# A change to a kernel

A Trainium2 kernel in raw Bass. Each change is traced through the code before it is run; then its result is given, and at the end why.

## The inputs

From the reference program:

~~~python
kernel_name = 'mk_sandwich_d1_jaxref_r4_a33b64'
~~~

The reference program's inputs, by name, type and shape:

~~~text
L0_attn_x: float32 [2, 1024, 512]
L0_attn_Wq: float32 [512, 512]
L0_attn_Wk: float32 [512, 512]
L0_attn_Wv: float32 [512, 512]
L0_attn_Wb: float32 [512, 16]
L0_attn_Wo: float32 [512, 512]
L0_attn_conv_q: float32 [4]
L0_attn_conv_k: float32 [4]
L0_attn_conv_v: float32 [4]
L0_attn_onorm_w: float32 [32]
L0_ffn_router_w: float32 [32, 512]
L0_ffn_e_bias: float32 [32]
L0_ffn_W_gate: float32 [32, 512, 256]
L0_ffn_W_up: float32 [32, 512, 256]
L0_ffn_W_down: float32 [32, 256, 512]
L0_ffn_shared_gate: float32 [512, 512]
L0_ffn_shared_up: float32 [512, 512]
L0_ffn_shared_down: float32 [512, 512]
~~~

## The kernel

This version passes the check below. Parts that the changes do not touch are left out, as marked.

~~~python
from contextlib import ExitStack
import concourse.bass as bass
from concourse import mybir
F32 = mybir.dt.float32
BF16 = mybir.dt.bfloat16
I32 = mybir.dt.int32
U32 = mybir.dt.uint32
ALU = mybir.AluOpType
ACT = mybir.ActivationFunctionType
AX_X = mybir.AxisListType.X
P = 128
B, SEQ, D = 2, 1024, 512
H, DK = 16, 32
TT = 128
STEPS = SEQ // TT
KT = D // P
CT = H * DK // P
HT = P // DK
CH = 32
HB = CH // 2
J = TT // CH
COLS = B * TT
I8 = CT * B
G = I8 * J
TAPS = 4
HALO = TAPS - 1
NE, EI = 32, 256
NG, EG = 8, 4
TOPG, TOPK = 3, 4
SCALE = 2.5
NT = B * STEPS
NTOK = B * SEQ
CAP = -(-5 * NTOK // (4 * NE))
# ... lines 34 to 45 stand in the diff
    if section in "BG":
        return body
    if section == "O":
        return body - 1
    if section in "WH" or (section == "E" and body < STEPS + 2):
        return body - 2
    return body - 3
def pieces_of(body):
    done = dict.fromkeys("BRXHOGPWEFVY", 0)
    slots = []
    for letters in FILLS.get(body, FILL):
        slot = []
        for c in letters:
            if 0 <= step_of(body, c) < STEPS and not (body == STEPS + 1 and c == "E"):
                slot.append((c, step_of(body, c), done[c]))
                done[c] += 1
        slots.append(slot)
# ... lines 63 to 90 left out
def step_part(nc, ctx, dram, shared):
    def sb(name, shape, dt=F32):
        return ctx.enter_context(nc.sbuf_tensor(name, shape, dt))
    def sem(name):
        return ctx.enter_context(nc.semaphore(name))
    (x, Wq, Wk, Wv, Wb, Wo, conv_q, conv_k, conv_v, onorm_w, router_w, e_bias,
     s_gate, s_up, s_down, x2_d, h_d, acc_d, side_d, beta_d) = dram
    wring, ident, eps_ln, iota_e = shared["wring"], shared["ident"], shared["eps_ln"], shared["iota_e"]
    before, ones, slots_i, spare, tile_1, token = (shared[n] for n in ("before", "ones", "slots_i", "spare", "tile_1", "token"))
    route_m, route_w, route_k = shared["route_m"], shared["route_w"], shared["route_k"]
    wqkv = wring[:, :].rearrange("p (s k n) -> p s k n", s=3, k=KT)
    wb = sb("wb", [P, KT, H])
    wb_h = sb("wb_h", [P, KT, H])
    wo = sb("wo", [P, CT, D])
    wr = sb("wr", [P, KT, 4 * NE])
    sg_w = sb("sg_w", [P, KT, FF])
    su_w = sb("su_w", [P, KT, FF])
    sd_w = sb("sd_w", [P, FT, D])
    taps = sb("taps", [P, 3, TAPS])
    onw = sb("onw", [P, 1])
    ebias = sb("ebias", [P, NE])
# ... lines 112 to 115 left out
    iota_g = sb("iota_g", [P, NG])
# ... lines 117 to 124 left out
    cv = sb("cv", [P, 3, I8, TT])
# ... lines 126 to 137 left out
    first_cols = sig[:, 2, 0:HB * HB].rearrange("p (c j) -> p c j", c=HB)
    mid_cols = sig[:, 2, HB * HB:2 * HB * HB].rearrange("p (c j) -> p c j", c=HB)
    inv_pad = sb("inv_pad", [P, 2, HB * (CH + 1)])
    inv = inv_pad[:, :, :].rearrange("p a r -> p (a r)")[:, 0:CH * CH].rearrange("p (j k) -> p j k", k=CH)
    inv_diag = inv_pad[:, :, 0:HB * CH].rearrange("p a (j k) -> p a j k", k=CH)[:, :, :, 0:HB]
# ... lines 143 to 148 left out
    o_ch = sb("o_ch", [P, I8, TT])
    o_r = sb("o_r", [P, I8 * TT])
    x2 = sb("x2", [P, B, D])
    h = sb("h", [P, B, D])
# ... lines 153 to 171 stand in the diff
    consts = sem("consts")
    consts_go = sem("consts_go")
    first_go = sem("first_go")
    first_consts = sem("first_consts")
    proj_in = [sem(f"proj_in{n}") for n in range(3)]
    weights_in = sem("weights_in")
    small_in = sem("small_in")
    wo_scaled = sem("wo_scaled")
# ... lines 180 to 208 left out
    o_done = sem("o_done")
# ... lines 210 to 218 left out
    gate_sig = sem("gate_sig")
    hid_ready = sem("hid_ready")
    acc_ready = sem("acc_ready")
    acc_out = sem("acc_out")
# ... lines 223 to 229 stand in the diff
        return slice(DK * n, DK * n + DK)
    block = ctx.enter_context(nc.Block())
# ... lines 232 to 251 stand in the diff
            sp.dma_start(x_in[:, :, :], x.rearrange("b (t p) d -> t p b d", p=TT)[s]).then_inc(x_loaded, 16)
        def load_residual(s):
            sp.dma_start(x_res[:, :, :], x.rearrange("b (t p) d -> t p b d", p=TT)[s]).then_inc(xres_loaded, 16)
        def rows(s):
            sp.wait_ge(h_ready, s + 1)
            sp.dma_start(x2_d.rearrange("(b t p) d -> t p b d", p=TT, b=B)[s], x2[:, :, :]).then_inc(rows_out, 16)
            sp.dma_start(h_d[0:NTOK, :].rearrange("(b t p) d -> t p b d", p=TT, b=B)[s], h[:, :, :]).then_inc(rows_out, 16)
# ... lines 259 to 264 stand in the diff
        def move_beta(s):
            sp.wait_ge(beta_ready, s + 1)
            if s > 0:
                sp.wait_ge(beta_in, 16 * s)
            sp.dma_start(beta_d[:, :], b16[:, :]).then_inc(beta_out, 16)
            sp.wait_ge(beta_out, 16 * (s + 1))
# ... lines 271 to 277 stand in the diff
            if s + 2 < STEPS:
                load_x(s + 2)
            if s == 1:
                load_residual(0)
# ... lines 282 to 295 left out
    def _(pool):
# ... lines 297 to 308 left out
        g.iota(iota_g[:, :], pattern=[[1, NG]], base=0, channel_multiplier=0, allow_small_or_imprecise_dtypes=True)
        g.iota(iota_e[:, :], pattern=[[1, NE]], base=0, channel_multiplier=0, allow_small_or_imprecise_dtypes=True)
        g.memset(before[:, :], 1.0)
        g.memset(ones[:, :], 1.0)
        g.iota(slots_i[:, :], pattern=[[1, CAP]], base=0, channel_multiplier=0, allow_small_or_imprecise_dtypes=True)
        g.iota(spare[:, :], pattern=[[0, 1]], base=NTOK + P, channel_multiplier=1, allow_small_or_imprecise_dtypes=True)
        g.iota(tile_1[:, :], pattern=[[1, NT]], base=1, channel_multiplier=0, allow_small_or_imprecise_dtypes=True)
        g.iota(token[:, :], pattern=[[0, 1]], base=0, channel_multiplier=1, allow_small_or_imprecise_dtypes=True)
# ... lines 317 to 322 left out
            pool.wait_ge(consts_go, made[0])
        for n in range(HT):
            alone(g.memset(headsm[quad(n), quad(n)], 1.0 / DK))
            alone(g.affine_select(out=upto[quad(n), :], in_=upto[quad(n), :], compare_op=ALU.is_ge, fill=0.0,
# ... lines 327 to 333 stand in the diff
    @block.tensor
    def _(pe):
        te = nc.tensor
        def turn_x(s):
            pe.wait_ge(xn_ready, s + 1)
            for n in range(2):
                ring.wait_free(pe, "X", s, n)
                bank = ring.bank("X", s, n)
                for k in range(2):
                    for b in range(B):
                        kt = 2 * n + k
# ... lines 345 to 351 stand in the diff
                pe.wait_ge(o_out, J * (s - 1))
            for kt in range(KT):
                m = te.matmul(ps_c[1][0:H, COLS:2 * COLS], wb_h[:, kt, :], xnT[:, kt, :], start=(kt == 0), stop=(kt == KT - 1))
            m.then_inc(beta_done, 1)
        def project(s, n, c):
            w, half = (1, 0, 2)[n // 2], n % 2
            if c == 0:
                pe.wait_ge(xnT_ready, 2 * (s + 1))
                pe.wait_ge(proj_in[w], 16)
                ring.wait_free(pe, "P", s, n)
            bank = ring.bank("P", s, n)
            ct = 2 * half + c
            for kt in range(KT):
                m = te.matmul(bank[:, c * COLS:(c + 1) * COLS], wqkv[:, w, kt, ct * P:(ct + 1) * P], xnT[:, kt, :],
# ... lines 366 to 378 left out
        def core(s, fill):
            kq, gram_q = kqs[s % 2], 1 + s % 2
            for j in range(J):
# ... lines 382 to 384 left out
                if J * s + j > 0:
                    pe.wait_ge(state_ready, J * s + j)
# ... lines 387 to 392 left out
                if j == 0:
                    pe.wait_ge(beta_ready, min(s + 2, STEPS))
                    if s >= 2:
                        pe.wait_ge(score_ready, s - 1)
                    pe.wait_ge(inv_ready, s + 1)
                if J * s + j > 0:
                    pe.wait_ge(o_out, J * s + j)
                pe.wait_ge(resid_ready, J * s + j + 1)
# ... lines 401 to 405 left out
                pe.wait_ge(unew_ready, J * s + j + 1)
# ... lines 407 to 426 left out
        def out_proj(s, b, ct):
            if ct == 0:
                pe.wait_ge(on_ready, s + 1)
                pe.wait_ge(wo_scaled, 1)
                ring.wait_free(pe, "W", s, b)
            bank = ring.bank("W", s, b)
            m = te.matmul(bank[:, :], o_ch[:, ct * B + b, :], wo[:, ct, :], start=(ct == 0), stop=(ct == CT - 1))
            if ct == CT - 1:
                m.then_inc(ring.full("W", s, b), 1)
        def turn_h(s):
            pe.wait_ge(h_ready, s + 1)
            for n in range(2):
                ring.wait_free(pe, "H", s, n)
                bank = ring.bank("H", s, n)
                for k in range(2):
                    for b in range(B):
                        kt = 2 * n + k
# ... lines 444 to 449 stand in the diff
            for b in range(B):
                for kt in range(KT):
                    m = te.matmul(ps_c[1][:, b * P:(b + 1) * P], hT[:, kt, b * TT:(b + 1) * TT], wr[:, kt, :], start=(kt == 0), stop=(kt == KT - 1))
            m.then_inc(score_done, 1)
        def shared_up(s, section, a, q):
            half, w = "EF".index(section), (sg_w, su_w)[a]
            if q == 0:
                pe.wait_ge(weights_in, 16 * 4)
# ... lines 458 to 512 left out
    def _(act):
        sc_e = nc.scalar
        class Steps:
            count = 0
        def link(ins):
            Steps.count += 1
            ins.then_inc(act_step, 1)
            act.wait_ge(act_step, Steps.count)
# ... lines 521 to 523 left out
        def rstd(n, s):
            act.wait_ge(stats_ready[n], s + 1)
            link(sc_e.activation(rs[:, n, :], mv[:, n, :, 1], ACT.Ln, bias=eps_ln[:, 0:1]))
            sc_e.activation(rs[:, n, :], rs[:, n, :], ACT.Exp, scale=-0.5).then_inc(rs_ready[n], 1)
        def sigmoid(dst, src, done=None):
# ... lines 529 to 531 left out
        def release(*job):
            act.sem_inc(ring.free(*job), 1)
        def take_x(s):
            for n in range(2):
# ... lines 536 to 538 left out
                act.sem_inc(xnT_ready, 1)
        def take_beta(s):
# ... lines 541 to 545 left out
            sc_e.activation(b16[:, :], b16[:, :], ACT.Exp, scale=-1.0).then_inc(beta_ready, 1)
        def take_projection(s, n):
            a, half = n // 2, n % 2
            w = (1, 0, 2)[a]
            if s > 0 and half == 0:
                act.wait_ge(halo_done, 3 * (s - 1) + a + 1)
                if w == 2:
                    act.wait_ge(v_turned, s)
                else:
                    act.wait_ge(kq_ready, 2 * s)
            ring.wait_full(act, "P", s, n)
            bank = ring.bank("P", s, n)[:, :].rearrange("p (i t) -> p i t", t=TT)
            sc_e.activation(pre[:, w, 4 * half:4 * half + 4, HALO:], bank, ACT.Copy)
            link(sc_e.activation(cv[:, w, 4 * half:4 * half + 4, :], bank, ACT.Copy, scale=taps[:, w, TAPS - 1:TAPS]))
            release("P", s, n)
            if half == 1:
                act.sem_inc(pre_ready[w], 1)
        def silu_factor(s, w):
            act.wait_ge(conv_done[w], s + 1)
            slot = (1, 0, 2)[w]
            sigmoid(sig[:, slot, :], cv[:, w, :, :].rearrange("p i t -> p (i t)")).then_inc(sig_ready[w], 1)
        def square_q(s):
            act.wait_ge(kq_ready, 2 * (s + 1))
            sc_e.activation(q_sq[:, :].rearrange("p (g c) -> p g c", c=CH), kqs[s % 2][:, :, 1, :], ACT.Square).then_inc(qsq_ready, 1)
        def key_norms(s):
            act.wait_ge(ksum_ready, s + 1)
            link(sc_e.activation(knorm[:, :], ksum[:, :], ACT.Ln))
            sc_e.activation(knorm[:, :], knorm[:, :], ACT.Exp, scale=0.5).then_inc(knorm_ready, 1)
        def take_new(s, j):
            act.wait_ge(solved, J * s + j + 1)
            sc_e.activation(unew[:, :, :], ps_c[(j + 1) % 2][:, 0:256].rearrange("p (i d) -> p i d", d=DK), ACT.Copy).then_inc(unew_ready, 1)
        def take_output(s, j):
            act.wait_ge(o_done, J * s + j + 1)
            link(sc_e.activation(o_ch[:, :, j * CH:(j + 1) * CH], ps_c[j % 2][:, :].rearrange("p (i a c) -> p i a c", a=2, c=CH)[:, :, 1, :], ACT.Copy))
            act.sem_inc(o_out, 1)
        def square_output():
            sc_e.activation(o_r[:, :], o_ch[:, :, :].rearrange("p i t -> p (i t)"), ACT.Square).then_inc(osq_ready, 1)
        def output_norm(s):
            ring.wait_full(act, "O", s, 1)
            for half in range(2):
                part = o_r[:, half * 512:(half + 1) * 512]
                ring.wait_full(act, "O", s, half)
                link(sc_e.activation(part, ring.bank("O", s, half)[:, :], ACT.Ln, bias=eps_rms[:, 0:1]))
                release("O", s, half)
                link(sc_e.activation(part, part, ACT.Exp, scale=-0.5))
            act.sem_inc(onorm_ready, 1)
        def take_h(s):
            for n in range(2):
                ring.wait_full(act, "H", s, n)
                link(sc_e.activation(hT[:, 2 * n:2 * n + 2, :], ring.bank("H", s, n)[:, :].rearrange("p (k c) -> p k c", k=2), ACT.Copy))
                release("H", s, n)
# ... lines 597 to 607 stand in the diff
                act.wait_ge(rows_out, 32 * s)
            for b in range(B):
                link(sc_e.activation(x2[:, b, :], ring.bank("W", s, b)[:, :], ACT.Identity, bias=shift[:, 1, b:b + 1], scale=rs[:, 1, b:b + 1]))
                release("W", s, b)
            act.sem_inc(y_scaled, 1)
        def scale_h(s):
            act.wait_ge(shift_ready[2], s + 1)
            for b in range(B):
                last = sc_e.activation(h[:, b, :], x2[:, b, :], ACT.Identity, bias=shift[:, 2, b:b + 1], scale=rs[:, 2, b:b + 1])
# ... lines 617 to 621 left out
        def take_shared(s, b):
# ... lines 623 to 625 left out
            ring.wait_full(act, "VY"[b], s, 0)
            link(sc_e.activation(acc_sb[:, b, :], ring.bank("VY"[b], s, 0)[:, :], ACT.Copy))
            release("VY"[b], s, 0)
            if b == B - 1:
                act.sem_inc(acc_ready, 1)
        sc_e.preload_act_table_set("natural_log_exp_and_others")
        act.wait_ge(first_consts, 1)
# ... lines 633 to 645 stand in the diff
        for n in range(BANKS["P"]):
            take_projection(1, n)
        end_steps()
        def body(s):
            core, last, old = s - 1, s - 2, s - 3
            new = s < STEPS
            nxt = s + 1 < STEPS
            if new:
# ... lines 654 to 656 left out
            if old >= 0:
                take_scores(old)
            take_new(core, 0)
            if new:
                silu_factor(s, 1)
                silu_factor(s, 0)
            take_output(core, 0)
            if last >= 0:
                rstd(1, last)
                scale_y(last)
            if nxt:
                take_projection(s + 1, 0)
# ... lines 669 to 678 stand in the diff
            if old >= 0:
                gate_factor(old, 1)
            if new:
                key_norms(s)
            take_new(core, 2)
            if nxt:
                take_projection(s + 1, 2)
            if last >= 0:
                take_h(last)
            if nxt:
                take_projection(s + 1, 3)
                take_projection(s + 1, 4)
            take_output(core, 2)
            square_q(core)
            if s + 2 < STEPS:
                rstd(0, s + 2)
            if old >= 0:
# ... lines 696 to 724 left out
    def _(dve):
        v = nc.vector
        class Steps:
            count = 0
        def link(ins):
            Steps.count += 1
            ins.then_inc(dve_step, 1)
            dve.wait_ge(dve_step, Steps.count)
# ... lines 733 to 744 left out
        def first_moments(s):
            dve.wait_ge(x_loaded, 16 * (s + 1))
            moments(0, s, [x_in[:, b, :] for b in range(B)])
        def first_scale(s):
            dve.wait_ge(rs_ready[0], s + 1)
            for b in range(B):
                last = v.tensor_scalar(x_in[:, b, :], x_in[:, b, :], mv[:, 0, b, 0:1], rs[:, 0, b:b + 1], ALU.subtract, ALU.mult)
            last.then_inc(xn_ready, 1)
        def first_norm(s):
            first_moments(s)
            first_scale(s)
        def conv(a, w, s):
            conv_begin(w, s)
            conv_end(w, s)
# ... lines 759 to 761 left out
        def conv_begin(w, s):
            dve.wait_ge(pre_ready[w], s + 1)
            tap(w, 0)
        def conv_end(w, s):
            tap(w, 1)
            tap(w, 2)
            dve.sem_inc(conv_done[w], 1)
            link(v.tensor_copy(pre[:, w, :, 0:HALO], pre[:, w, :, TT:TT + HALO]))
            dve.sem_inc(halo_done, 1)
        def silu_kq(a, w, s):
            slot = (1, 0, 2)[w]
            dve.wait_ge(sig_ready[w], s + 1)
            link(v.tensor_tensor(kqs[s % 2][:, :, a, :], flat(cv[:, w, :, :]).rearrange("p (g c) -> p g c", c=CH), sig[:, slot, :].rearrange("p (g c) -> p g c", c=CH), ALU.mult))
            dve.sem_inc(kq_ready, 1)
# ... lines 776 to 778 left out
        def turn_v(s):
            link(v.transpose(v_toks[s % 2][:, :, :], flat(cv[:, 2, :, :]).rearrange("p (g c) -> p g c", c=CH)))
            dve.sem_inc(v_turned, 1)
        def turn_k(s):
            link(v.transpose(k_tok[:, :, :], kqs[s % 2][:, :, 0, :]))
        def masks(s, j):
            ring.wait_full(dve, "G", s, j)
            bank = ring.bank("G", s, j)[:, :].rearrange("p (i a c) -> p a i c", i=I8, a=2)
            both = grams[:, 0:2 + s % 2:1 + s % 2, :, :].rearrange("p a (i j) c -> p j a i c", j=J)[:, j]
            link(v.tensor_tensor(both, bank, upto[:, :].rearrange("p (a i c) -> p a i c", i=1, a=1).to_broadcast([P, 2, I8, CH]), ALU.mult))
            dve.sem_inc(ring.free("G", s, j), 1)
        def problems():
            link(v.transpose(inv, grams[:, 0, :, :].rearrange("p g c -> p c g")))
        def row_weights(s):
            link(v.tensor_scalar(ksum[:, :].rearrange("p (c o) -> p c o", o=1), inv_ones, L2_EPS, None, ALU.add))
            dve.sem_inc(ksum_ready, 1)
            link(v.reciprocal(weight[:, :], ksum[:, :]))
            dve.wait_ge(beta_in, 16 * (s + 1))
            link(v.scalar_tensor_tensor(out=weight[:, :], in0=weight[:, :], scalar=-1.0, in1=beta[:, :], op0=ALU.mult, op1=ALU.mult))
            dve.sem_inc(weight_done, 1)
            halves = weight[:, :].rearrange("p (a j o) -> p a j o", a=2, o=1)
            link(v.tensor_tensor(inv_diag, inv_diag, halves.to_broadcast([P, 2, HB, HB]), ALU.mult))
            link(v.memset(inv_ones, 1.0))
# ... lines 802 to 809 left out
        def inverse_diagonal(columns):
            for j in columns:
                n = HB - 1 - j
                t = prod[:, 0:2 * n * j].rearrange("p (a i k) -> p a i k", a=2, k=j)
                link(v.tensor_tensor(t, inv_diag[:, :, j + 1:HB, j:j + 1].to_broadcast([P, 2, n, j]),
                                     inv_diag[:, :, j:j + 1, 0:j].to_broadcast([P, 2, n, j]), ALU.mult))
                link(v.tensor_tensor(inv_diag[:, :, j + 1:HB, 0:j], inv_diag[:, :, j + 1:HB, 0:j], t, ALU.add))
# ... lines 817 to 829 left out
        def inverse_by_token():
            link(v.transpose(invT[:, :, :].rearrange("p g c -> p c g"), inv))
            dve.sem_inc(inv_ready, 1)
        def hidden_gate(s, half):
            gate = "EF"[half], s, 0
            out = sh_h[:, 2 * half:2 * half + 2, :].rearrange("p f c -> p (f c)")
            dve.wait_ge(gate_sig, 2 * s + half + 1)
            link(v.tensor_tensor(out, ring.bank(*gate)[:, :], out, ALU.mult))
            dve.sem_inc(ring.free(*gate), 1)
        def hidden_up(s, half):
            up = "EF"[half], s, 1
            out = sh_h[:, 2 * half:2 * half + 2, :].rearrange("p f c -> p (f c)")
            ring.wait_full(dve, *up)
            link(v.tensor_tensor(out, ring.bank(*up)[:, :], out, ALU.mult))
            dve.sem_inc(ring.free(*up), 1)
            if half == 1:
                dve.sem_inc(hid_ready, 1)
        def residual(s, j):
            dve.wait_ge(ks_done, J * s + j + 1)
            link(v.transpose(resid[:, :, :], ps_c[j % 2][:, :].rearrange("p (i a c) -> p i a c", a=2, c=CH)[:, :, 0, :]))
            v.tensor_tensor(resid[:, :, :], resid[:, :, :], v_toks[s % 2][:, :, :].rearrange("p (i j) d -> p j i d", j=J)[:, j], ALU.subtract).then_inc(resid_ready, 1)
        def next_state(s, j):
            now, new = state[j % 2], state[(j + 1) % 2]
            dve.wait_ge(ds_done, J * s + j + 1)
            v.tensor_tensor(new[:, :, :], now[:, :, :], ps_c[(j + 1) % 2][:, 0:256].rearrange("p (i d) -> p i d", d=DK), ALU.add).then_inc(state_ready, 1)
        def output_sums(s):
            dve.wait_ge(qsq_ready, s + 1)
            dve.wait_ge(osq_ready, s + 1)
            v.scalar_tensor_tensor(out=o_r[:, :], in0=q_sq[:, :], scalar=RMS_EPS * DK * DK, in1=o_r[:, :], op0=ALU.mult, op1=ALU.add).then_inc(sums_ready, 1)
        def scale_output(s):
            dve.wait_ge(onorm_ready, s + 1)
            v.tensor_tensor(flat(o_ch[:, :, :]), flat(o_ch[:, :, :]), o_r[:, :], ALU.mult).then_inc(on_ready, 1)
# ... lines 862 to 865 left out
        def mean_shift(n, s):
            dve.wait_ge(rs_ready[n], s + 1)
            v.scalar_tensor_tensor(out=shift[:, n, :], in0=mv[:, n, :, 0], scalar=-1.0, in1=rs[:, n, :], op0=ALU.mult, op1=ALU.mult).then_inc(shift_ready[n], 1)
        def rows_residual(s):
            dve.wait_ge(y_scaled, s + 1)
# ... lines 871 to 939 stand in the diff
            below_times_first(n)
        first_norm(2)
        scale_v(0)
# ... lines 943 to 963 stand in the diff
                rows_moments(last)
            if new:
                conv_begin(2, s)
            if last >= 0:
                mean_shift(1, last)
            residual(core, 1)
            if new:
                conv_end(2, s)
            if last >= 0:
# ... lines 973 to 991 stand in the diff
            if new:
# ... lines 993 to 999 stand in the diff
            if new:
                scale_v(s)
                inverse_diagonal(range(8, HB - 1))
                column_weights()
# ... lines 1004 to 1014 stand in the diff
            output_sums(core)
            if new:
                below_times_first(1)
            if s + 2 < STEPS:
# ... lines 1019 to 1043 stand in the diff
def expert_part(nc, ctx, dram, shared):
    def sb(name, shape, dt=F32):
        return ctx.enter_context(nc.sbuf_tensor(name, shape, dt))
    def sem(name):
        return ctx.enter_context(nc.semaphore(name))
    W_gate, W_up, W_down, x2_d, h_d, acc_d, side_d, out = dram
    wring, ident, eps, iota_e = shared["wring"], shared["ident"], shared["eps_ln"], shared["iota_e"]
    before, ones, slots_i, spare, tile_1, token = (shared[n] for n in ("before", "ones", "slots_i", "spare", "tile_1", "token"))
    route_m, route_w, route_k = shared["route_m"], shared["route_w"], shared["route_k"]
# ... lines 1053 to 1069 left out
    rest = sb("rest", [P, NT, NE])
# ... lines 1071 to 1148 left out
    def since(eng, semaphore, e, count, each=1):
        if not (isinstance(e, int) and count <= 0):
            eng.wait_ge(semaphore, each * count)
# ... lines 1152 to 1184 left out
    def _(pool):
# ... lines 1186 to 1190 left out
        g.tensor_tensor(fact[:, :, :, 3, :], pick_of[:, :, :, :],
                        tile_1[:, :].rearrange("p (t a b) -> p t a b", a=1, b=1).to_broadcast([P, NT, TOPK, NE]), ALU.mult).then_inc(tile_facts, 1)
        def gather(e, q):
# ... lines 1194 to 1196 left out
            pool.sem_inc(pool_passed, 1)
            g.indirect_dma_start(out=xg[q % XG][0:CAP, :], out_offset=None, in_=h_d[:, :],
                                 in_offset=bass.IndirectOffsetOnAxis(ap=gidx[q % XG][0:CAP, 0:1], axis=0)).then_inc(gathered[q % XG], 16)
        def scatter(e, q):
# ... lines 1201 to 1209 left out
            pool.sem_inc(pool_passed, 1)
            g.indirect_dma_start(out=rows[:, :], out_offset=bass.IndirectOffsetOnAxis(ap=sidx[q % 4][0:CAP, 0:1], axis=0),
                                 in_=ys[q % 4][0:CAP, :], in_offset=None, compute_op=ALU.add).then_inc(done, 16)
# ... lines 1213 to 1222 left out
        for n in range(STEPS):
            pool.wait_ge(side_in[n], 16)
            g.dma_start(tile_in[n], acc_t[n], accum_op=ALU.add).then_inc(z_in[n], 16)
        for n in range(STEPS):
            pool.wait_ge(z_norm, n + 1)
            pool.wait_ge(r_in, 16)
            g.tensor_tensor(tile_in[n][:, 1, :], tile_in[n][:, 1, :], r_all[:, 2 * n + 1, :], ALU.add).then_inc(z_second, 1)
    @block.tensor
    def _(pe):
        te = nc.tensor
        masks = route_m[:, :, :, :].rearrange("p b t e -> p (b t e)")
# ... lines 1234 to 1279 left out
    def _(act):
        sc_e = nc.scalar
        def rows(e, q):
            act.wait_ge(turned, e + 1)
            since(act, gu_done, e, e - 1)
            sc_e.activation(xgT[q % 2][:, :, 0:CAP], ps_x[q % 2][:, :].rearrange("p (k c) -> p k c", k=KT)[:, :, 0:CAP], ACT.Copy).then_inc(xgT_ready, 1)
        def gate(e, q):
            act.wait_ge(gu_done, e + 1)
            s = sg[q % 2][:, :, :]
            sc_e.activation(s, ps_g[q % 2][:, 0:2 * P].rearrange("p (i c) -> p i c", i=2)[:, :, 0:CAP], ACT.Exp, scale=-1.0).then_inc(act_chain, 1)
            act.wait_ge(act_chain, 1)
            sc_e.activation(s, s, ACT.Ln, bias=1.0).then_inc(act_chain, 1)
            act.wait_ge(act_chain, 2)
            act.sem_clear(act_chain)
            sc_e.activation(s, s, ACT.Exp, scale=-1.0).then_inc(sg_ready, 1)
# ... lines 1295 to 1300 left out
        sc_e.activation(fact[:, :, :, 4, :], pick_of[:, :, :, :], ACT.Copy, scale=token[:, 0:1]).then_inc(token_facts, 1)
# ... lines 1302 to 1304 left out
        def z_inverse(r, q):
            act.wait_ge(z_stats, ZQ * r + q + 1)
            sc_e.activation(z_rs[q][:, :], z_mv[q][:, :, 1], ACT.Ln, bias=eps[:, 0:1]).then_inc(act_chain, 1)
            act.wait_ge(act_chain, 1)
            act.sem_clear(act_chain)
            sc_e.activation(z_rs[q][:, :], z_rs[q][:, :], ACT.Exp, scale=-0.5).then_inc(z_rstd, 1)
# ... lines 1311 to 1321 left out
    def _(dve):
        v = nc.vector
        class Steps:
            count = 0
        def link(ins):
            Steps.count += 1
            ins.then_inc(dve_chain, 1)
            dve.wait_ge(dve_chain, Steps.count)
# ... lines 1330 to 1336 left out
        v.tensor_tensor(pick_of[:, :, :, :], picks.rearrange("p t (k o) -> p t k o", o=1).to_broadcast([P, NT, TOPK, NE]),
                        iota_e[:, :].rearrange("p (a b e) -> p a b e", a=1, b=1).to_broadcast([P, NT, TOPK, NE]), ALU.is_equal).then_inc(picks_ready, 1)
# ... lines 1339 to 1347 left out
        for n in range(3):
            last = v.tensor_tensor(fact[:, :, :, n, :], pick_of[:, :, :, :], over_picks(w_part[:, n]), ALU.mult)
        last.then_inc(facts_ready, 1)
        for n in range(NT // QT):
            part = slice(n * QT, (n + 1) * QT)
            v.tensor_tensor(at_slot[:, part, :, :], slot[:, part, :].rearrange("p t (k o) -> p t k o", o=1).to_broadcast([P, QT, TOPK, CAP]),
                            slots_i[:, :].rearrange("p (a b c) -> p a b c", a=1, b=1).to_broadcast([P, QT, TOPK, CAP]), ALU.is_equal).then_inc(slots_ready, 1)
# ... lines 1355 to 1357 left out
        link(v.scalar_tensor_tensor(out=row_f[0:CAP, :], in0=t_[:, 3, :], scalar=float(P), in1=t_[:, 4, :], op0=ALU.mult, op1=ALU.add))
        link(v.tensor_scalar(tmp_f[0:CAP, :], t_[:, 3, :], 0.0, None, ALU.is_equal))
        link(v.scalar_tensor_tensor(out=row_f[0:CAP, :], in0=tmp_f[0:CAP, :], scalar=spare[0:CAP, 0:1], in1=row_f[0:CAP, :], op0=ALU.mult, op1=ALU.add))
        v.tensor_scalar(row_i[0:CAP, :], row_f[0:CAP, :], float(-P), None, ALU.add).then_inc(rows_ready, 1)
# ... lines 1362 to 1364 left out
        def gate(e, q):
# ... lines 1366 to 1368 left out
            v.tensor_tensor(hid[q % 2][:, :, :], gates[:, 0], sg[q % 2][:, :, :], ALU.mult).then_inc(gated, 1)
            dve.wait_ge(gated, e + 1)
            v.tensor_tensor(hid[q % 2][:, :, :], gates[:, 1], hid[q % 2][:, :, :], ALU.mult).then_inc(hid_ready, 1)
        def weigh(e, q):
# ... lines 1373 to 1375 left out
            v.tensor_scalar(ys[q % 4][0:CAP, :], ps_y[q % 2][0:CAP, :], slot_w[0:CAP, bass.ds(e, 1)], None, ALU.mult).then_inc(ys_ready, 1)
# ... lines 1377 to 1394 left out
        def z_bias(r, q):
            dve.wait_ge(z_rstd, ZQ * r + q + 1)
            v.scalar_tensor_tensor(out=z_shift[q][:, :], in0=z_mv[q][:, :, 0], scalar=-1.0, in1=z_rs[q][:, :], op0=ALU.mult, op1=ALU.mult).then_inc(z_shifts, 1)
        def z_add(r, q):
# ... lines 1399 to 1401 left out
            v.tensor_tensor(tile_in[n][:, 0, :], tile_in[n][:, 0, :], r_all[:, 2 * n, :], ALU.add).then_inc(z_first, 1)
# ... lines 1403 to 1409 left out
def delta_moe_layer(nc, x, Wq, Wk, Wv, Wb, Wo, conv_q, conv_k, conv_v, onorm_w, router_w, e_bias,
# ... lines 1411 to 1416 left out
    with ExitStack() as both:
        def sb(name, shape, dt=F32):
            return both.enter_context(nc.sbuf_tensor(name, shape, dt))
        shared = dict(
            wring=sb("wring", [P, 2 * 3 * 1024]),
            route_m=sb("route_m", [P, B, STEPS, NE], BF16),
            route_w=sb("route_w", [P, B, STEPS, NE]),
            route_k=sb("route_k", [P, B, STEPS, TOPK]),
            ident=sb("ident", [P, P]),
            eps_ln=sb("eps_ln", [P, 1]),
            iota_e=sb("iota_e", [P, NE]),
            before=sb("before", [P, P], BF16),
# ... lines 1429 to 1442 left out
def kernel(**inputs):
# ... lines 1444 to 1449 left out
    for name in _INS:
# ... lines 1451 to 1453 left out
        args.append(nc.dram_tensor(f"in_{name}", a.shape, _mybir.dt.from_np(a.dtype), kind="ExternalInput").ap())
# ... lines 1455 to 1458 left out
~~~

## The check

Each version is built for the chip and then run in the instruction-level simulator with its race detector on. The run must end, and the outputs must be finite and agree with the reference within bounds. A version can fail by a data race, a semaphore race, a deadlock, NaN or inf, wrong values, a read of memory that it has not written, or a refusal by the build. The simulator fills memory that was never written with NaN and refuses most reads of bytes that still belong to an earlier tile.

## Change 1, to the kernel above

~~~diff
--- before.py
+++ after.py
@@ -34,12 +34,13 @@
 FF = 512
 FT = FF // P
 LN_EPS, L2_EPS, RMS_EPS = 1e-5, 1e-6, 1e-5
-SMALL = 1 + 1 + HT + 3 + 4
+SMALL = 1 + HT + 4
 RING = 6
 PIECES = dict(X=1, H=1, O=1, G=4, P=12, W=8, E=8, F=8, V=4, Y=4)
 BANKS = dict(X=2, H=2, O=2, G=4, P=6, W=2, E=2, F=2, V=1, Y=1)
 FILL = ["BXRWW", "WWW", "WWW", "PP", "GPP", "GFF", "GFF", "GFF", "FFPP", "HPP", "PP", "VVVV", "YYYY", "PP", "", "EEEEOEEEE"]
-FILLS = {0: ["BGGGGXPPPPPPPPPPPP"], STEPS + 1: ["RWWWWWWWWFFFFFFFFVVVVYYYYH"], STEPS + 2: ["REEEEEEEEFFFFFFFFVVVVYYYY"]}
+FILLS = {0: ["BGGGGXPPPPPPPPPPPP"],
+         STEPS: ["RWW", "WW", "WW", "WW", "FFF", "F", "F", "FF", "FH", "VV", "V", "VY", "YYY", "EE", "E", "EEOEEE"], STEPS + 1: ["RWWWWWWWWFFFFFFFFVVVVYYYYH"], STEPS + 2: ["REEEEEEEEFFFFFFFFVVVVYYYY"]}
 def step_of(body, section):
     if section in "XP":
         return body + 1
@@ -153,19 +154,26 @@
     hT = sb("hT", [P, KT, COLS])
     sh_h = sb("sh_h", [P, FT, COLS])
     acc_sb = sb("acc_sb", [P, B, D])
-    score = sb("score", [P, B, NE])
-    sc = sb("sc", [P, B, NE])
-    grp = sb("grp", [P, 4, B, NG, 2])
-    gs = sb("gs", [P, B, NG])
-    top = sb("top", [P, B, 2, 8])
-    topi = sb("topi", [P, B, 2, 8], U32)
-    topf = sb("topf", [P, B, 2, 8])
-    gmask = sb("gmask", [P, B, NG])
-    masked = sb("masked", [P, B, NE])
-    picked = sb("picked", [P, B, NE])
-    weigh = sb("weigh", [P, B, NE])
-    wsum = sb("wsum", [P, B])
-    hot = sb("hot", [P, B * TOPK * NE])
+    score = sb("score", [P, STEPS, B, NE])
+    ROUTED = 2
+    MT = ROUTED * B
+    room = [0]
+    def work(width):
+        at = room[0]
+        room[0] += MT * width
+        return cv[:, :, :, :].rearrange("p w i t -> p (w i t)")[:, at:at + MT * width]
+    sc = work(NE).rearrange("p (m e) -> p m e", e=NE)
+    grp = work(4 * NG * 2).rearrange("p (a m g n) -> p a m g n", a=4, m=MT, n=2)
+    gs = work(NG).rearrange("p (m g) -> p m g", g=NG)
+    top = work(16).rearrange("p (m a k) -> p m a k", a=2, k=8)
+    topf = work(16).rearrange("p (m a k) -> p m a k", a=2, k=8)
+    gmask = work(NG).rearrange("p (m g) -> p m g", g=NG)
+    masked = work(NE).rearrange("p (m e) -> p m e", e=NE)
+    picked = work(NE).rearrange("p (m e) -> p m e", e=NE)
+    weigh = work(NE).rearrange("p (m e) -> p m e", e=NE)
+    wsum = work(1)
+    hot = work(TOPK * NE)
+    topi = sb("topi", [P, MT, 2, 8], U32)
     banks = [ctx.enter_context(nc.psum_tensor(f"bank{n}", [P, 512], F32)) for n in range(8)]
     ring = Ring(banks[:RING], [sem(f"filled{n}") for n in range(RING)], [sem(f"freed{n}") for n in range(RING)])
     ps_c = banks[6:8]
@@ -223,7 +231,8 @@
     side_zero = sem("side_zero")
     score_done = sem("score_done")
     score_ready = sem("score_ready")
-    score_used = sem("score_used")
+    taps_in = sem("taps_in")
+    wb_in = sem("wb_in")
     dve_step = sem("dve_step")
     act_step = sem("act_step")
     def quad(n):
@@ -232,20 +241,17 @@
     @block.sync
     def _(sp):
         sp.dma_start(x_in[:, :, :], x[:, 0:TT, :].rearrange("b p d -> p b d")).then_inc(x_loaded, 16)
-        small = [(wb[:, :, :], Wb.rearrange("(k p) n -> p k n", p=P)),
-                 (ebias[:, :], e_bias.rearrange("(o n) -> o n", o=1).to_broadcast([P, NE]))]
+        sp.dma_start(wqkv[:, 1, :, :], Wk.rearrange("(k p) n -> p k n", p=P)).then_inc(proj_in[1], 16)
+        for n, w in ((1, conv_k), (0, conv_q), (2, conv_v)):
+            sp.dma_start(taps[:, n, :], w.rearrange("(o n) -> o n", o=1).to_broadcast([P, TAPS])).then_inc(taps_in, 16)
+        for n, w in ((0, Wq), (2, Wv)):
+            sp.dma_start(wqkv[:, n, :, :], w.rearrange("(k p) n -> p k n", p=P)).then_inc(proj_in[n], 16)
+        sp.dma_start(wb[:, :, :], Wb.rearrange("(k p) n -> p k n", p=P)).then_inc(wb_in, 16)
+        small = [(ebias[:, :], e_bias.rearrange("(o n) -> o n", o=1).to_broadcast([P, NE]))]
         for n in range(HT):
             small.append((onw[quad(n), :], onorm_w.rearrange("(n o) -> n o", o=1)))
-        for n, w in enumerate((conv_q, conv_k, conv_v)):
-            small.append((taps[:, n, :], w.rearrange("(o n) -> o n", o=1).to_broadcast([P, TAPS])))
         for n in range(4):
             small.append((wr[:, :, NE * n:NE * n + NE], router_w.rearrange("(k p) e -> p k e", p=P)))
-        for dst, src in small:
-            sp.dma_start(dst, src).then_inc(small_in, 16)
-        for n, w in ((1, Wk), (0, Wq), (2, Wv)):
-            sp.dma_start(wqkv[:, n, :, :], w.rearrange("(k p) n -> p k n", p=P)).then_inc(proj_in[n], 16)
-        for dst, src in ((wo, Wo), (sg_w, s_gate), (su_w, s_up), (sd_w, s_down)):
-            sp.dma_start(dst[:, :, :], src.rearrange("(k p) n -> p k n", p=P)).then_inc(weights_in, 16)
         assert len(small) == SMALL
         def load_x(s):
             sp.wait_ge(xnT_ready, 2 * s)
@@ -259,6 +265,11 @@
         def shared_out(s):
             sp.wait_ge(acc_ready, s + 1)
             sp.dma_start(acc_d[0:NTOK, :].rearrange("(b t p) d -> t p b d", p=TT, b=B)[s], acc_sb[:, :, :]).then_inc(acc_out, 16)
+        load_x(1)
+        for dst, src in ((wo, Wo), (sg_w, s_gate), (su_w, s_up), (sd_w, s_down)):
+            sp.dma_start(dst[:, :, :], src.rearrange("(k p) n -> p k n", p=P)).then_inc(weights_in, 16)
+        for dst, src in small:
+            sp.dma_start(dst, src).then_inc(small_in, 16)
         sp.wait_ge(consts, 1)
         sp.dma_start(h_d[NTOK:NTOK + CAP, :], acc_sb[0:CAP, 0, :]).then_inc(acc_out, 16)
         sp.dma_start(acc_d[NTOK:NTOK + CAP, :], acc_sb[0:CAP, 0, :]).then_inc(acc_out, 16)
@@ -271,7 +282,6 @@
             if s > 0:
                 sp.wait_ge(weight_done, s)
             sp.dma_start(beta[:, :], beta_d.rearrange("h (g c) -> (h g) c", c=CH)).then_inc(beta_in, 16)
-        load_x(1)
         for s in range(STEPS + 3):
             if s < STEPS:
                 move_beta(s)
@@ -327,7 +337,7 @@
                                   base=0, pattern=[[1, CH]], channel_multiplier=-1))
         g.affine_select(out=before[:, :], in_=before[:, :], compare_op=ALU.is_gt, fill=0.0,
                         base=0, pattern=[[1, P]], channel_multiplier=-1).then_inc(consts, 1)
-        pool.wait_ge(small_in, 16 * SMALL)
+        pool.wait_ge(wb_in, 16)
         for kt in range(KT):
             ins = g.tensor_copy(wb_h[:, kt, :].rearrange("p (a c) -> p a c", c=CT), wb[:, kt, :].rearrange("p (c a) -> p a c", c=CT))
         ins.then_inc(heads_ready, 1)
@@ -345,7 +355,6 @@
                         m = te.transpose(bank[:, k * COLS + b * TT:k * COLS + (b + 1) * TT], x_in[:, b, kt * P:(kt + 1) * P], ident[:, :])
                 m.then_inc(ring.full("X", s, n), 1)
         def betas(s):
-            pe.wait_ge(small_in, 16 * SMALL)
             pe.wait_ge(heads_ready, 1)
             pe.wait_ge(xnT_ready, 2 * (s + 1))
             if s > 1:
@@ -444,6 +453,7 @@
                         m = te.transpose(bank[:, k * COLS + b * TT:k * COLS + (b + 1) * TT], h[:, b, kt * P:(kt + 1) * P], ident[:, :])
                 m.then_inc(ring.full("H", s, n), 1)
         def router(s):
+            pe.wait_ge(small_in, 16 * SMALL)
             pe.wait_ge(hT_ready, 2 * (s + 1))
             pe.wait_ge(beta_ready, min(s + 4, STEPS))
             pe.wait_ge(o_out, J * min(s + 2, STEPS))
@@ -597,11 +607,10 @@
                 act.sem_inc(hT_ready, 1)
         def take_scores(s):
             act.wait_ge(score_done, s + 1)
-            if s > 0:
-                act.wait_ge(score_used, s)
-            link(sc_e.activation(score[:, :, :], ps_c[1][:, 0:256].rearrange("p (b e) -> p b e", b=B)[:, :, 0:NE], ACT.Exp, scale=-1.0))
-            link(sc_e.activation(score[:, :, :], score[:, :, :], ACT.Ln, bias=1.0))
-            sc_e.activation(score[:, :, :], score[:, :, :], ACT.Exp, scale=-1.0).then_inc(score_ready, 1)
+            new = score[:, s, :, :]
+            link(sc_e.activation(new, ps_c[1][:, 0:256].rearrange("p (b e) -> p b e", b=B)[:, :, 0:NE], ACT.Exp, scale=-1.0))
+            link(sc_e.activation(new, new, ACT.Ln, bias=1.0))
+            sc_e.activation(new, new, ACT.Exp, scale=-1.0).then_inc(score_ready, 1)
         def scale_y(s):
             act.wait_ge(shift_ready[1], s + 1)
             if s > 0:
@@ -633,13 +642,16 @@
         rstd(0, 0)
         take_x(0)
         act.wait_ge(consts, 1)
-        act.wait_ge(small_in, 16 * SMALL)
-        for n in range(BANKS["P"]):
+        act.wait_ge(taps_in, 16 * 3)
+        for n in range(4):
             take_projection(0, n)
+        silu_factor(0, 1)
+        take_projection(0, 4)
+        silu_factor(0, 0)
+        take_projection(0, 5)
+        rstd(0, 1)
         take_beta(0)
-        for w in (1, 0, 2):
-            silu_factor(0, w)
-        rstd(0, 1)
+        silu_factor(0, 2)
         take_x(1)
         key_norms(0)
         rstd(0, 2)
@@ -669,10 +681,10 @@
             take_new(core, 1)
             if nxt:
                 take_projection(s + 1, 1)
-            if new:
-                silu_factor(s, 2)
             if last >= 0:
                 rstd(2, last)
+            if new:
+                silu_factor(s, 2)
             take_output(core, 1)
             if last >= 0:
                 scale_h(last)
@@ -871,69 +883,75 @@
             dve.wait_ge(xres_loaded, 16 * (s + 1))
             link(v.tensor_tensor(x2[:, :, :], x2[:, :, :], x_res[:, :, :], ALU.add))
             moments(2, s, [x2[:, b, :] for b in range(B)])
-        def one_hot(dst, index, iota, n, count, width):
-            t = hot[:, 0:B * count * width].rearrange("p (b k e) -> p b k e", b=B, k=count)
-            link(v.tensor_tensor(t, iota[:, :].rearrange("p (a b e) -> p a b e", a=1, b=1).to_broadcast([P, B, count, width]),
-                                 index[:, :, n, 0:count].rearrange("p b (k o) -> p b k o", o=1).to_broadcast([P, B, count, width]), ALU.is_equal))
-            link(v.tensor_reduce(dst[:, :, :], t.rearrange("p b k e -> p b e k"), AX_X, ALU.add))
-        def route_scores(s):
-            dve.wait_ge(score_ready, s + 1)
-            link(v.tensor_tensor(sc[:, :, :], score[:, :, :], ebias[:, :].rearrange("p (o e) -> p o e", o=1).to_broadcast([P, B, NE]), ALU.add))
-            four = sc[:, :, :].rearrange("p b (g e) -> p b g e", e=EG)
-            v.tensor_tensor(grp[:, 0, :, :, :], four[:, :, :, 0:2], four[:, :, :, 2:4], ALU.max)
-            link(v.tensor_tensor(grp[:, 1, :, :, :], four[:, :, :, 0:2], four[:, :, :, 2:4], ALU.min))
-            hi, lo = grp[:, 0], grp[:, 1]
-            v.tensor_tensor(grp[:, 2, :, :, 0], hi[:, :, :, 0], hi[:, :, :, 1], ALU.max)
-            v.tensor_tensor(grp[:, 2, :, :, 1], hi[:, :, :, 0], hi[:, :, :, 1], ALU.min)
-            link(v.tensor_tensor(grp[:, 3, :, :, 0], lo[:, :, :, 0], lo[:, :, :, 1], ALU.max))
-            link(v.tensor_tensor(grp[:, 3, :, :, 1], grp[:, 2, :, :, 1], grp[:, 3, :, :, 0], ALU.max))
-            link(v.tensor_tensor(gs[:, :, :], grp[:, 2, :, :, 0], grp[:, 3, :, :, 1], ALU.add))
-        def route_groups(s):
-            four = sc[:, :, :].rearrange("p b (g e) -> p b g e", e=EG)
-            for b in range(B):
-                link(v.max(top[:, b, 0, :], gs[:, b, :]))
-                last = v.max_index(topi[:, b, 0, :], top[:, b, 0, :], gs[:, b, :])
+        def one_hot(dst, index, iota, n, m, count, width):
+            t = hot[:, 0:m * count * width].rearrange("p (m k e) -> p m k e", m=m, k=count)
+            link(v.tensor_tensor(t, iota[:, :].rearrange("p (a b e) -> p a b e", a=1, b=1).to_broadcast([P, m, count, width]),
+                                 index[:, 0:m, n, 0:count].rearrange("p m (k o) -> p m k o", o=1).to_broadcast([P, m, count, width]), ALU.is_equal))
+            link(v.tensor_reduce(dst[:, 0:m, :], t.rearrange("p m k e -> p m e k"), AX_X, ALU.add))
+        def route_scores(s, n=1):
+            m = n * B
+            dve.wait_ge(score_ready, s + n)
+            link(v.tensor_tensor(sc[:, 0:m, :], score[:, s:s + n, :, :].rearrange("p s b e -> p (s b) e"),
+                                 ebias[:, :].rearrange("p (o e) -> p o e", o=1).to_broadcast([P, m, NE]), ALU.add))
+            four = sc[:, 0:m, :].rearrange("p m (g e) -> p m g e", e=EG)
+            hi, lo, both, rest = (grp[:, a, 0:m] for a in range(4))
+            v.tensor_tensor(hi, four[:, :, :, 0:2], four[:, :, :, 2:4], ALU.max)
+            link(v.tensor_tensor(lo, four[:, :, :, 0:2], four[:, :, :, 2:4], ALU.min))
+            v.tensor_tensor(both[:, :, :, 0], hi[:, :, :, 0], hi[:, :, :, 1], ALU.max)
+            v.tensor_tensor(both[:, :, :, 1], hi[:, :, :, 0], hi[:, :, :, 1], ALU.min)
+            link(v.tensor_tensor(rest[:, :, :, 0], lo[:, :, :, 0], lo[:, :, :, 1], ALU.max))
+            link(v.tensor_tensor(rest[:, :, :, 1], both[:, :, :, 1], rest[:, :, :, 0], ALU.max))
+            link(v.tensor_tensor(gs[:, 0:m, :], both[:, :, :, 0], rest[:, :, :, 1], ALU.add))
+        def best(src, a, m):
+            for n in range(m):
+                link(v.max(top[:, n, a, :], src[:, n, :]))
+                last = v.max_index(topi[:, n, a, :], top[:, n, a, :], src[:, n, :])
             link(last)
-            link(v.tensor_copy(topf[:, :, 0, :], topi[:, :, 0, :]))
-            one_hot(gmask, topf, iota_g, 0, TOPG, NG)
-            link(v.tensor_tensor(masked[:, :, :].rearrange("p b (g e) -> p b g e", e=EG), four,
-                                 gmask[:, :, :].rearrange("p b (g o) -> p b g o", o=1).to_broadcast([P, B, NG, EG]), ALU.mult))
-        def route_experts(s):
-            for b in range(B):
-                link(v.max(top[:, b, 1, :], masked[:, b, :]))
-                last = v.max_index(topi[:, b, 1, :], top[:, b, 1, :], masked[:, b, :])
-            link(last)
-            link(v.tensor_copy(topf[:, :, 1, :], topi[:, :, 1, :]))
-            one_hot(picked, topf, iota_e, 1, TOPK, NE)
-            link(v.tensor_tensor(weigh[:, :, :], picked[:, :, :], score[:, :, :], ALU.mult))
-            dve.sem_inc(score_used, 1)
-            link(v.tensor_reduce(wsum[:, :], weigh[:, :, :], AX_X, ALU.add))
-            link(v.tensor_scalar(wsum[:, :], wsum[:, :], 1e-20, None, ALU.add))
-            link(v.reciprocal(wsum[:, :], wsum[:, :]))
-            v.scalar_tensor_tensor(out=route_w[:, :, s, :], in0=weigh[:, :, :], scalar=SCALE,
-                                   in1=wsum[:, :].rearrange("p (b o) -> p b o", o=1).to_broadcast([P, B, NE]), op0=ALU.mult, op1=ALU.mult)
-            v.tensor_copy(route_m[:, :, s, :], picked[:, :, :])
-            link(v.tensor_copy(route_k[:, :, s, :], topf[:, :, 1, 0:TOPK]))
+            link(v.tensor_copy(topf[:, 0:m, a, :], topi[:, 0:m, a, :]))
+        def route_groups(s, n=1):
+            m = n * B
+            best(gs, 0, m)
+            one_hot(gmask, topf, iota_g, 0, m, TOPG, NG)
+            link(v.tensor_tensor(masked[:, 0:m, :].rearrange("p m (g e) -> p m g e", e=EG), sc[:, 0:m, :].rearrange("p m (g e) -> p m g e", e=EG),
+                                 gmask[:, 0:m, :].rearrange("p m (g o) -> p m g o", o=1).to_broadcast([P, m, NG, EG]), ALU.mult))
+        def route_best(s, n=1):
+            best(masked, 1, n * B)
+        def route_weights(s, n=1):
+            m = n * B
+            def by_step(t):
+                return t[:, :, s:s + n, :].rearrange("p b s e -> p s b e")
+            def tiles(t, width):
+                return t.rearrange("p (s b) e -> p s b e", b=B)[:, :, :, 0:width]
+            one_hot(picked, topf, iota_e, 1, m, TOPK, NE)
+            link(v.tensor_tensor(weigh[:, 0:m, :], picked[:, 0:m, :], score[:, s:s + n, :, :].rearrange("p s b e -> p (s b) e"), ALU.mult))
+            link(v.tensor_reduce(wsum[:, 0:m], weigh[:, 0:m, :], AX_X, ALU.add))
+            link(v.tensor_scalar(wsum[:, 0:m], wsum[:, 0:m], 1e-20, None, ALU.add))
+            link(v.reciprocal(wsum[:, 0:m], wsum[:, 0:m]))
+            link(v.scalar_tensor_tensor(out=weigh[:, 0:m, :], in0=weigh[:, 0:m, :], scalar=SCALE,
+                                        in1=wsum[:, 0:m].rearrange("p (m o) -> p m o", o=1).to_broadcast([P, m, NE]), op0=ALU.mult, op1=ALU.mult))
+            v.tensor_copy(by_step(route_w), tiles(weigh[:, 0:m, :], NE))
+            v.tensor_copy(by_step(route_m), tiles(picked[:, 0:m, :], NE))
+            link(v.tensor_copy(by_step(route_k), tiles(topf[:, 0:m, 1, :], TOPK)))
         first_norm(0)
         dve.wait_ge(consts, 1)
-        dve.wait_ge(small_in, 16 * SMALL)
-        for a, w in enumerate((1, 0, 2)):
-            conv(a, w, 0)
-        for a, w in enumerate((1, 0)):
-            silu_kq(a, w, 0)
+        dve.wait_ge(taps_in, 16 * 3)
+        conv(0, 1, 0)
+        first_moments(1)
+        conv(1, 0, 0)
+        silu_kq(0, 1, 0)
+        turn_k(0)
+        first_scale(1)
+        silu_kq(1, 0, 0)
+        conv_begin(2, 0)
+        conv_end(2, 0)
+        for j in range(J):
+            masks(0, j)
+        problems()
+        row_weights(0)
+        inverse_diagonal(range(1, 8))
         silu_v(0)
         turn_v(0)
-        turn_k(0)
-        for j in range(J):
-            masks(0, j)
-        first_norm(1)
-        dve.wait_ge(weights_in, 16 * 4)
-        for ct in range(CT):
-            last = v.tensor_scalar(wo[:, ct, :], wo[:, ct, :], onw[:, 0:1], None, ALU.mult)
-        last.then_inc(wo_scaled, 1)
-        problems()
-        row_weights(0)
-        inverse_diagonal(range(1, HB - 1))
+        inverse_diagonal(range(8, HB - 1))
         column_weights()
         turn_first()
         for n in range(2):
@@ -943,21 +961,22 @@
         for n in range(2):
             second_times(n)
         inverse_by_token()
+        dve.wait_ge(small_in, 16 * SMALL)
+        dve.wait_ge(weights_in, 16 * 4)
+        for ct in range(CT):
+            last = v.tensor_scalar(wo[:, ct, :], wo[:, ct, :], onw[:, 0:1], None, ALU.mult)
+        last.then_inc(wo_scaled, 1)
         end_steps()
         def body(s):
             core, last, old = s - 1, s - 2, s - 3
             new = s < STEPS
             residual(core, 0)
-            if old >= 0:
-                hidden_gate(old, 0)
             if new:
                 conv(0, 1, s)
                 conv(1, 0, s)
             next_state(core, 0)
             if new:
                 silu_kq(0, 1, s)
-            if old >= 0:
-                hidden_up(old, 0)
             if new:
                 silu_kq(1, 0, s)
             if last >= 0:
@@ -973,19 +992,21 @@
                 rows_residual(last)
             if new:
                 masks(s, 0)
+            if s == STEPS:
+                route_scores(0, 2)
+            next_state(core, 1)
+            if new:
+                masks(s, 1)
             if last >= 0:
                 mean_shift(2, last)
-            next_state(core, 1)
-            if new:
-                masks(s, 1)
-            if old >= 0:
-                route_scores(old)
             if new:
                 masks(s, 2)
                 silu_v(s)
                 turn_v(s)
                 masks(s, 3)
                 problems()
+            if s == STEPS:
+                route_groups(0, 2)
             residual(core, 2)
             if old >= 0:
                 hidden_gate(old, 1)
@@ -993,7 +1014,8 @@
                 row_weights(s)
             if old >= 0:
                 hidden_up(old, 1)
-                route_groups(old)
+            if s == STEPS:
+                route_best(0, 2)
             if new:
                 inverse_diagonal(range(1, 8))
             next_state(core, 2)
@@ -1004,11 +1026,14 @@
                 turn_first()
             if s + 2 < STEPS:
                 first_moments(s + 2)
+            if s == STEPS:
+                route_weights(0, 2)
+                route_scores(2, 2)
             residual(core, 3)
             if new:
                 below_times_first(0)
-            if old >= 0:
-                route_experts(old)
+            if s == STEPS:
+                route_groups(2, 2)
             next_state(core, 3)
             if new:
                 turn_k(s)
@@ -1019,25 +1044,30 @@
                 first_scale(s + 2)
             if new:
                 second_times(0)
+            if last >= 0:
+                hidden_gate(last, 0)
             scale_output(core)
+            if last >= 0:
+                hidden_up(last, 0)
             if new:
                 second_times(1)
                 inverse_by_token()
             end_steps()
         for s in range(1, STEPS + 1):
             body(s)
-        hidden_gate(STEPS - 2, 0)
-        hidden_up(STEPS - 2, 0)
+        route_best(2, 2)
+        route_weights(2, 2)
         rows_moments(STEPS - 1)
         mean_shift(1, STEPS - 1)
         hidden_gate(STEPS - 2, 1)
         rows_residual(STEPS - 1)
         hidden_up(STEPS - 2, 1)
         mean_shift(2, STEPS - 1)
-        for s in (STEPS - 2, STEPS - 1):
-            route_scores(s)
-            route_groups(s)
-            route_experts(s)
+        for s, n in ((4, 2), (6, 1), (7, 1)):
+            route_scores(s, n)
+            route_groups(s, n)
+            route_best(s, n)
+            route_weights(s, n)
         for half in range(2):
             hidden_gate(STEPS - 1, half)
             hidden_up(STEPS - 1, half)
~~~

### Trace

**1. Hunks in order.**
- SMALL is now 1 + HT + 4. FILLS gains a 16-slot entry for body STEPS = 8.
- `score` becomes [P, STEPS, B, NE]. The routing scratch becomes views of `cv`. `topi` grows.
- `score_used` goes; `taps_in` and `wb_in` come.
- SP issues Wk, taps, Wq, Wv, wb, then `load_x(1)`, the big weights and the small ones.
- Pool waits on `wb_in`. PE `betas` loses the small_in wait and `router` gains it.
- ACT: `take_scores` writes a slot per step, the prologue is reordered, and `rstd(2)` precedes `silu_factor(s, 2)`.
- DVE: routing is batched and moved to body 8 and the tail, the prologue is reordered, and `hidden_gate/up(., 0)` move to the end of the previous body.

**2. Small loads.** The list has ebias 1, onw 4 (HT = 128/32), wr 4: 9 = SMALL. Taps: three DMAs on `taps_in`, and ACT and DVE wait for the whole 48. `wb` is read by Pool after 16, and PE reads `wb_h` behind `heads_ready`. `wr` is read after `pe.wait_ge(small_in, 16 * SMALL)` in `router`. `onw` and `ebias` are read by DVE after its wait for 144, at the prologue's end. Every wait is for a full total, so mixed partial DMA increments cannot satisfy one early.

**3. SP order.** `load_x(1)` waits xnT_ready 2 before the big weights are issued. Can that block itself? `take_x(0)` needs x, ident and rstd(0,0), none behind it on SP. `project` needs proj_in, issued earlier. wo is needed only through `wo_scaled`, raised at the end of the DVE prologue, and `out_proj` first runs in body 2. No cycle.

**4. Size and layout of the scratch.** With MT = 4: sc 128, grp 256, gs 32, top 64, topf 64, gmask 32, masked, picked and weigh 384, wsum 4, hot 512. The sum is 1476 floats, and `cv` has 3·8·128 = 3072. The largest use is m = 4. `v.max` on gs reads 8 elements into 8. Operand patterns keep at most three free dimensions. `by_step` gives [P, n, B, w] and `tiles` gives the same. SBUF shrinks: score adds 1792 bytes and topi 128, while about 2.9 KiB of tensors go.

**5. Does anyone still use `cv` in body 8?** ACT writes it in `take_projection(s + 1, ...)` under `nxt`, so step 7's are written in body 7's predecessor range, for s + 1 = 7 at s = 6. ACT's sigmoid reads of step 7 end before `sig_ready[w]` 8, which `silu_kq` waits for and scale `silu_v` by design too. DVE's own reads are linked and earlier. The first routing call is `if s == STEPS: route_scores(0, 2)`. Neither `take_projection` nor `silu_factor` runs at s = 8. Closed by `nxt`, `new` and the `sig_ready` wait.

**6. Score slots.** `take_scores(old)` runs in body old + 3. `route_scores(0,2)` waits 2, `(2,2)` waits 4, `(4,2)` 6, `(6,1)` 7, `(7,1)` 8. Steps 0–7 are each covered once. Each step has its own bytes, so losing `score_used` leaves no overwrite. Did it also guard ps_c[1]? `router(s)` waits hT_ready 2(s+1), raised by `take_h(s)` in ACT's body s+2, after the linked `take_scores(s-1)`. That orders the read of the bank before its rewrite.

**7. Unlinked DVE instructions in `best`.** Each `max_index` reads the `top` that a linked `max` wrote, and the next writes another slot. `link(last)` precedes the copy to topf. DVE is a strict FIFO, and each earlier index instruction has a linked `max` after it. The final copies read weigh, picked and topf after a link. Nothing here loses a wait that the former two-tile loop had.

**8. FILLS[8].** Steps: R, F, V, Y = 5; W, H, E = 6; O = 7. Counts: W 2+2+2+2 = 8; F 3+1+1+2+1 = 8; H 1; V 2+1+1 = 4; Y 1+3 = 4; E 2+1+5 = 8; O 1. There are 16 slots. Bank order: W0 W1 F0 F1 H0 H1 V Y E0 E1 O0 O1. With six banks, V needs W0 freed, Y W1, E0 F0, E1 F1, O0 H0, O1 H1. Body 7 ended V Y E0 O0 O1 E1, so F0 needs step 5's E0 freed, done by `hidden_gate(5, 0)` at body 7's end.

**9. Does H overwrite hT under F?** `take_h(6)` waits for H full. The last F is in "FH", ahead of H on PE, and the Trainium skill's TensorE page says matmuls start and complete in program order. R is earlier still. Closed.

**10. V at slot 9.** It waits `hid_ready` for step 5, raised by `hidden_up(5,1)` after `residual(core, 2)`. That needs ks_done of j = 2, apparently issued ahead of the slot; the core's fill lines are left out. F1 is complete in slot 8. H in slot 8 needs h_ready 7, from `scale_h` after `take_output(core, 1)`, which depends on j = 1 only. No wait seen runs forward.

**11. Moved `hidden_gate(last, 0)`.** Body s handles s−2, which is the next body's old; body 8 handles 6, so dropping the tail pair is consistent. It needs gate_sig and E banks filled in the last slot. O there needs `output_sums(core)`, earlier on DVE. `hidden_up` comes after `scale_output`, and PE's second E bank needs nothing from later DVE work. `gate_factor(., 0)` on ACT is in lines left out; nothing printed places it behind an event that this DVE wait would hold back.

**12. Prologue.** ACT: P0–3, silu 1, P4, silu 0, P5, rstd(0,1), take_beta, silu 2, take_x(1), key_norms. DVE: conv w=1, moments(1), conv w=0, silu_kq, `first_scale(1)`. The last needs rstd(0,1), whose preceding ACT waits on DVE's convolutions are conv_done[1] and [0], already raised. `silu_factor(0, 2)` needs `conv_end(2,0)`, which follows `first_scale(1)`, and that does not wait for it. halo_done keeps the order w = 1, 0, 2. P4 and P5 reuse X banks freed by `take_x(0)`.

**13. `silu_v(0)` after `inverse_diagonal(range(1, 8))`.** sig slot 2 holds v's factor, and first_cols and mid_cols alias it; they are used from `turn_first()`, still later. The diagonal uses `prod`, whose allocation is left out, so no overlap is shown.

**14. `rstd(2,last)` before `silu_factor(s,2)`.** DVE raises its statistics in `rows_residual(last)`, before `silu_v(s)`. No cycle.

**15. Weighing.** No printed line shows a fault. The riskiest new access is the routing scratch over `cv`, closed by `if s == STEPS` with no projection or silu left. The residual risk is the placement of `prod` and the hidden slot order. The forecast is that the version passes.

Verdict before the run: it passes the check (chance of passing: 80 in 100).

### Result

The version failed with a data race.

~~~text
RaceCondition: Single-core race (core 0)
WRITE(o_ch) without proper synchronization with prior op READ(o_ch) which is PE instruction #5611, but this WRITE is only synchronized with PE instructions through #5610.
Prior Instruction I-6439 :  PE Matmult out=[dt.float32@bank5_set:[[512, 128], [1, 512]]] in=[dt.float32@wo_set+1024:[[2048, 128], [1, 512]], dt.float32@o_ch_set+640:[[1024, 128], [1, 128]]] start_tensor_calc=False stop_tensor_calc=False tile_size=(128, 128) tile_position=(0, 0) 
Current Instruction I-8339 : ACT Activation wait:S[o_done]>=29 out=[dt.float32@o_ch_set:[[1024, 128], [128, 8], [1, 32]]] in=[dt.float32@bank6_set+32:[[512, 128], [64, 8], [1, 32]], 0, 1, 0] func=ActivationFunctionType.Copy  update:S[act_step]++1
~~~

## Trying a fix

The write is ACT's `take_output(7, 0)`: `o_done` 29 is J·7 + 0 + 1, so it stands in body 8. The read is PE's `out_proj(6, 1, 2)`: `wo` offset 1024 is ct = 2, and `o_ch` offset 640 is row ct·B + b = 5. It is likely the seventh W piece, hence the first in slot 3 of the new `STEPS` entry, since slots 0 to 2 hold six. The wait covers PE only through #5610 and the read is #5611, so the output matmul of j = 0 likely stands just before slot 3. `FILL` keeps all eight W pieces in slots 0 to 2. The repair can put both late reads before that signal. Moving them keeps the new spread otherwise; `STEPS + 1` has no such core.

~~~diff
--- before.py
+++ after.py
@@ -41,5 +41,5 @@
 FILL = ["BXRWW", "WWW", "WWW", "PP", "GPP", "GFF", "GFF", "GFF", "FFPP", "HPP", "PP", "VVVV", "YYYY", "PP", "", "EEEEOEEEE"]
 FILLS = {0: ["BGGGGXPPPPPPPPPPPP"],
-         STEPS: ["RWW", "WW", "WW", "WW", "FFF", "F", "F", "FF", "FH", "VV", "V", "VY", "YYY", "EE", "E", "EEOEEE"], STEPS + 1: ["RWWWWWWWWFFFFFFFFVVVVYYYYH"], STEPS + 2: ["REEEEEEEEFFFFFFFFVVVVYYYY"]}
+         STEPS: ["RWW", "WWW", "WWW", "", "FFF", "F", "F", "FF", "FH", "VV", "V", "VY", "YYY", "EE", "E", "EEOEEE"], STEPS + 1: ["RWWWWWWWWFFFFFFFFVVVVYYYYH"], STEPS + 2: ["REEEEEEEEFFFFFFFFVVVVYYYY"]}
 def step_of(body, section):
     if section in "XP":
~~~

All eight W pieces now lie in slots 0 to 2, ahead of the `o_done` signal, as in the default list. Counts and bank order stay unchanged, with 16 slots; an empty slot already occurs in `FILL`. The message stopped the run in body 8, so a later race or wait in the moved H, V and E pieces or in the routing tail could still be hidden. The traced waits there give no cycle, so passing is likely. Chance of passing: 84 in 100.

The patched version passed the check.

The run confirms that with all eight W pieces in slots 0 to 2 the race is gone and no later fault shows, though the patched version was not run on a chip. The patch cures the fault by order in the PE program. It gives up the even 2 + 2 + 2 + 2 spread and leaves slot 3 without work. Where the `o_done` matmul stands was read from the message, as those lines are left out.

## Why change 1 failed

The rule comes from the message: the write to `o_ch` needs synchronization that covers the last read of it. The printed `act.wait_ge(o_done, J * s + j + 1)` is the only semaphore wait in `take_output` before the write. Before the change, `FILL` placed every W piece in slots 0 to 2, which by the message lie ahead of that increment in PE order, and the Trainium skill's TensorE page says matmuls complete in program order.

On a chip nothing orders the two either, so step 6's projection could take step 7's columns (not run).

The trace in hindsight. Step 8 is where the trace failed. It recounted "W 2+2+2+2 = 8" and the bank order, but treated slots only as a sequence of ring banks. It assumed that a W piece may sit in any slot if its bank is free and its total is right.

No step visited the source operand `o_ch` against `take_output`. The end of `out_proj` is signalled on `ring.full("W", s, b)`, but `take_output` does not wait for it. The only protection was placement. The new row moved two pieces into the fourth slot, which should have raised the question of which side of `o_done` they fall on.

Step 9 asked this kind of question for `hT` under F, yet not for `o_ch` under W. Step 15 accordingly named the `cv` scratch as the riskiest access, and the patched version passed with that scratch unchanged. Its forecast that the version passes was false. The space and scratch sums in step 4 recount correctly.

To carry over. When a fill table moves PE work to later slots, check each moved piece's source buffers against the next writer's wait. If that wait is a semaphore raised by other PE work, every moved read must stay ahead of that increment in PE order, unless another wait before the write covers the read.
